# A change to a kernel

A Trainium2 kernel in Tile. Each change is traced through the code before it is run; then its result is given, and at the end why.

## The reference

~~~python
import numpy as np
import jax
import jax.numpy as jnp
def _softmax(x, axis=-1):
    return jax.nn.softmax(x, axis=axis)
def _gelu(x):
    return jax.nn.gelu(x, approximate=True)
def _silu(x):
    return jax.nn.silu(x)
def _sigmoid(x):
    return jax.nn.sigmoid(x)
def _layernorm(x, axis=-1, eps=1e-05):
    m = jnp.mean(x, axis=axis, keepdims=True)
    v = jnp.var(x, axis=axis, keepdims=True)
    return (x - m) / jnp.sqrt(v + eps)
def _scatter_add(tgt, idx, src, axis=0):
    return tgt.at[idx].add(src)
def _segment_sum(src, seg, n):
    return jax.ops.segment_sum(src, seg, n)
kernel_name = 'mk_seq_preln_d1_jaxref_r4_29c9e0'
def setup_inputs(seed: int=0):
    np.random.seed(seed)
    _w = jnp.asarray
    def _L0_attn_setup():
        import jax, jax.numpy as jnp
        import numpy as np
        NUM_HEADS = 16
        def _l2_normalize_complex(z):
            n = jnp.sqrt(jnp.sum(jnp.abs(z) ** 2, axis=-1, keepdims=True))
            return z / n
        key = jax.random.key(seed)
        k1, k2, k3, k4 = jax.random.split(key, 4)
        B, S, D = (4, 1024, 512)
        scale = 1.0 / np.sqrt(D)
        return {'x': jax.random.normal(k1, (B, S, D), dtype=jnp.float32), 'W_q': jax.random.normal(k2, (D, D), dtype=jnp.float32) * scale, 'W_kv': jax.random.normal(k3, (D, D), dtype=jnp.float32) * scale, 'W_o': jax.random.normal(k4, (D, D), dtype=jnp.float32) * scale}
    _L0_attn_in = _L0_attn_setup()
    def _L0_ffn_setup():
        import jax, jax.numpy as jnp
        import numpy as np
        B, S, H, I = (1, 64, 512, 1536)
        def _quantized_matmul(x, w, scale):
            wq = w.astype(jnp.float8_e4m3fn).astype(x.dtype)
            y = jnp.einsum('bsi,io->bso', x, wq)
            return y * scale
        key = jax.random.key(seed)
        ks = jax.random.split(key, 7)
        return {'x': jax.random.normal(ks[0], (B, S, H), dtype=jnp.float32), 'gate_w': jax.random.normal(ks[1], (H, I), dtype=jnp.float32) * 0.02, 'up_w': jax.random.normal(ks[2], (H, I), dtype=jnp.float32) * 0.02, 'down_w': jax.random.normal(ks[3], (I, H), dtype=jnp.float32) * 0.02, 'gate_scale': jax.random.uniform(ks[4], (I,), dtype=jnp.float32, minval=0.5, maxval=1.5), 'up_scale': jax.random.uniform(ks[5], (I,), dtype=jnp.float32, minval=0.5, maxval=1.5), 'down_scale': jax.random.uniform(ks[6], (H,), dtype=jnp.float32, minval=0.5, maxval=1.5)}
    _L0_ffn_in = _L0_ffn_setup()
    _d = {'L0_attn_x': _L0_attn_in['x'], 'L0_attn_W_q': _L0_attn_in['W_q'], 'L0_attn_W_kv': _L0_attn_in['W_kv'], 'L0_attn_W_o': _L0_attn_in['W_o'], 'L0_ffn_gate_w': _L0_ffn_in['gate_w'], 'L0_ffn_up_w': _L0_ffn_in['up_w'], 'L0_ffn_down_w': _L0_ffn_in['down_w'], 'L0_ffn_gate_scale': _L0_ffn_in['gate_scale'], 'L0_ffn_up_scale': _L0_ffn_in['up_scale'], 'L0_ffn_down_scale': _L0_ffn_in['down_scale']}
    _x0 = _d['L0_attn_x']
    _d['L0_attn_x'] = jax.random.normal(jax.random.fold_in(jax.random.key(seed), 1), (4, 512, 512), dtype=_x0.dtype)
    del _x0
    return _d
def reference(L0_attn_x, L0_attn_W_q, L0_attn_W_kv, L0_attn_W_o, L0_ffn_gate_w, L0_ffn_up_w, L0_ffn_down_w, L0_ffn_gate_scale, L0_ffn_up_scale, L0_ffn_down_scale):
    def _L0_attn_ref(x, W_q, W_kv, W_o):
        import jax, jax.numpy as jnp
        import numpy as np
        NUM_HEADS = 16
        def _l2_normalize_complex(z):
            n = jnp.sqrt(jnp.sum(jnp.abs(z) ** 2, axis=-1, keepdims=True))
            return z / n
        B, S, D = x.shape
        H = NUM_HEADS
        hd = D // H
        q = (x @ W_q.T).reshape(B, S, H, hd)
        kv = (x @ W_kv.T).reshape(B, S, H, hd)
        qf = jnp.fft.fft(q, axis=-1)
        kvf = jnp.fft.fft(kv, axis=-1)
        qf = _l2_normalize_complex(qf)
        kvf = _l2_normalize_complex(kvf)
        kvf = jnp.cumsum(kvf, axis=1)
        qv = qf * kvf
        values_hat = jnp.fft.ifft(qv, axis=-1).real.astype(x.dtype)
        values_hat = values_hat.reshape(B, S, D)
        return values_hat @ W_o.T
    def _L0_ffn_ref(x, gate_w, up_w, down_w, gate_scale, up_scale, down_scale):
        import jax, jax.numpy as jnp
        import numpy as np
        B, S, H, I = (1, 64, 512, 1536)
        def _quantized_matmul(x, w, scale):
            wq = w.astype(jnp.float8_e4m3fn).astype(x.dtype)
            y = jnp.einsum('bsi,io->bso', x, wq)
            return y * scale
        gate = jax.nn.silu(_quantized_matmul(x, gate_w, gate_scale))
        up = _quantized_matmul(x, up_w, up_scale)
        fuse = gate * up
        return _quantized_matmul(fuse, down_w, down_scale)
    x = L0_attn_x
    x = x + _L0_attn_ref(_layernorm(x, axis=-1), L0_attn_W_q, L0_attn_W_kv, L0_attn_W_o)
    x = x + _L0_ffn_ref(_layernorm(x, axis=-1), L0_ffn_gate_w, L0_ffn_up_w, L0_ffn_down_w, L0_ffn_gate_scale, L0_ffn_up_scale, L0_ffn_down_scale)
    return x
_drawn_inputs = setup_inputs
def setup_inputs(seed=0):
    import zlib
    import numpy as np
    out = dict(_drawn_inputs(seed))
    spreads = {}
    factors = {}
    for name, (base, spread) in spreads.items():
        noise = np.random.default_rng([zlib.crc32(name.encode()), seed]).standard_normal(out[name].shape)
        drawn = base * np.exp(spread * noise) if base else spread * noise
        out[name] = jnp.asarray(drawn.astype(out[name].dtype))
    for name, factor in factors.items():
        out[name] = (out[name] * factor).astype(out[name].dtype)
    return out
~~~

## The kernel

This version passes the check below.

~~~python
from contextlib import ExitStack
import concourse.bass as bass
import concourse.tile as tile
from concourse import mybir
from concourse._compat import with_exitstack
F32 = mybir.dt.float32
I32 = mybir.dt.int32
AF = mybir.ActivationFunctionType
ALU = mybir.AluOpType
AX = mybir.AxisListType
PSUM = bass.MemoryType.PSUM
P = 128
HD = 32
HK = HD // 2
EPS = 1e-5
E4M3_MIN_NORMAL = 2.0**-6
E4M3_OVERFLOW = 464.0
ROUNDER = 1.5 * 2.0**20
HUGE = 3.0e38
@with_exitstack
def tile_fft_attention_then_fp8_ffn(
    ctx: ExitStack,
    tc: tile.TileContext,
    x: bass.AP,
    w_q: bass.AP,
    w_kv: bass.AP,
    w_oT: bass.AP,
    gate_w: bass.AP,
    up_w: bass.AP,
    down_w: bass.AP,
    gate_scale: bass.AP,
    up_scale: bass.AP,
    down_scale: bass.AP,
    tables: bass.AP,
    out: bass.AP,
):
    nc = tc.nc
    B, S, D = x.shape
    FF = gate_w.shape[1]
    H = D // HD
    KC = D // P
    MC = FF // P
    TC = S // P
    const = ctx.enter_context(tc.tile_pool(name="const", bufs=1))
    work = ctx.enter_context(tc.tile_pool(name="work", bufs=2))
    ps = ctx.enter_context(tc.tile_pool(name="ps", bufs=2, space=PSUM))
    tab = const.tile([P, 5, P], F32, name="tab")
    nc.sync.dma_start(tab, tables)
    fwd, inv, tri, ones, ident = (tab[:, i, :] for i in range(5))
    xt = {}
    def load_x(b, c):
        t = work.tile([P, D], F32, tag="x", name=f"x_{b}_{c}", bufs=3)
        nc.sync.dma_start(t, x[b, c * P : (c + 1) * P, :])
        xt[b, c] = t
    chunks = [(b, c) for b in range(B) for c in range(TC)]
    load_x(*chunks[0])
    wq = const.tile([P, KC, D], F32, name="wq")
    wkv = const.tile([P, KC, D], F32, name="wkv")
    wo = const.tile([P, KC, D], F32, name="wo")
    wg = const.tile([P, KC, FF], F32, name="wg")
    wu = const.tile([P, KC, FF], F32, name="wu")
    wd = const.tile([P, MC, D], F32, name="wd")
    gus = const.tile([P, 2, MC], F32, name="gus")
    dsc = const.tile([P, D], F32, name="dsc")
    nhalf = const.tile([P, 2 * H], F32, name="nhalf")
    nc.gpsimd.memset(nhalf, -0.5)
    setup = tc.tile_pool(name="setup", bufs=3)
    sp = setup.__enter__()
    raw = []
    for i, w in enumerate((w_q, w_kv, w_oT)):
        t = sp.tile([P, KC, D], F32, tag="st", name=f"raw{i}")
        (nc.scalar if i == 1 else nc.sync).dma_start(t, w.rearrange("(k p) n -> p k n", p=P))
        raw.append(t)
    for w, src in ((wg, gate_w), (wu, up_w)):
        for k in range(KC):
            nc.gpsimd.dma_start(w[:, k, :], src[k * P : (k + 1) * P, :])
    for g in range(MC // KC):
        nc.gpsimd.dma_start(
            wd[:, g * KC : (g + 1) * KC, :],
            down_w[g * KC * P : (g + 1) * KC * P, :].rearrange("(k p) n -> p k n", p=P),
        )
    nc.scalar.dma_start(gus[:, 0, :], gate_scale)
    nc.scalar.dma_start(gus[:, 1, :], up_scale)
    nc.scalar.dma_start(dsc, down_scale.partition_broadcast(P))
    for w, r in ((wq, raw[0]), (wkv, raw[1])):
        for i in range(KC):
            pw = ps.tile([P, D], F32, tag="mm", name="pw", bufs=3)
            for j in range(KC):
                nc.tensor.matmul(
                    pw[:, j * P : (j + 1) * P],
                    lhsT=r[:, j, i * P : (i + 1) * P],
                    rhs=fwd,
                    start=True,
                    stop=True,
                )
            nc.scalar.copy(w[:, i, :], pw)
    for j in range(KC):
        pw = ps.tile([P, D], F32, tag="mm", name="pw", bufs=3)
        nc.tensor.matmul(pw, lhsT=inv, rhs=raw[2][:, j, :], start=True, stop=True)
        nc.scalar.copy(wo[:, j, :], pw)
    QN = 512
    def quantize(w):
        t = sp.tile([P, 3, QN], F32, tag="st", name="qt")
        a, m, big = (t[:, i, :] for i in range(3))
        nc.scalar.activation(a, w, AF.Abs)
        nc.gpsimd.tensor_scalar(big, a, E4M3_OVERFLOW, HUGE, ALU.is_gt, ALU.mult)
        nc.vector.tensor_scalar(
            m.bitcast(I32), w.bitcast(I32), 0x7F800000, None, ALU.bitwise_and
        )
        nc.vector.scalar_tensor_tensor(m, m, E4M3_MIN_NORMAL, big, ALU.max, ALU.add)
        nc.vector.scalar_tensor_tensor(a, m, ROUNDER, w, ALU.mult, ALU.add)
        nc.vector.scalar_tensor_tensor(w, m, -ROUNDER, a, ALU.mult, ALU.add)
    to_quantize = [
        w[:, k, n : n + QN] for w in (wg, wu) for k in range(KC) for n in range(0, FF, QN)
    ] + [wd[:, k, :] for k in range(MC)]
    def norm_transpose(src, dst, name):
        st = work.tile([P, 6], F32, tag="st6", name=f"st_{name}")
        nc.vector.bn_stats(st, src)
        mv = work.tile([P, 2], F32, tag="mv", name=f"mv_{name}")
        nc.vector.bn_aggr(mv, st)
        rstd = work.tile([P, 1], F32, tag="rstd", name=f"rstd_{name}")
        nc.gpsimd.tensor_scalar(rstd, mv[:, 1:2], EPS, None, ALU.add)
        nc.gpsimd.tensor_tensor(rstd, rstd, nhalf[:, 0:1], ALU.pow)
        xn = work.tile([P, D], F32, tag="xn", name=f"xn_{name}")
        nc.vector.tensor_scalar(xn, src, mv[:, 0:1], rstd, ALU.subtract, ALU.mult)
        transpose(xn, dst, name)
    def transpose(src, dst, name):
        pt = ps.tile([P, KC, P], F32, tag="tp", name=f"pt_{name}")
        for k in range(KC):
            nc.tensor.transpose(pt[:, k, :], src[:, k * P : (k + 1) * P], ident)
        nc.scalar.copy(dst, pt)
    def heads(t):
        return t.rearrange("p (h f) -> p h f", f=HD)
    yt = {}
    ynT = {}
    def attention(b):
        ynT[b] = work.tile([P, KC, S], F32, tag="ynT", name=f"ynT_{b}")
        before = None
        last = None
        for c in range(TC):
            nm = f"{b}_{c}"
            i = b * TC + c
            if i + 1 < len(chunks):
                load_x(*chunks[i + 1])
            xc = xt.pop((b, c))
            xnT = work.tile([P, KC, P], F32, tag="T", name=f"xnT_{nm}", bufs=3)
            norm_transpose(xc, xnT, f"a{nm}")
            spec = []
            ss = work.tile([P, 2, H], F32, tag="ss", name=f"ss_{nm}")
            for j, w in enumerate((wq, wkv)):
                pq = ps.tile([P, D], F32, tag="mm", name=f"pq{j}_{nm}", bufs=3)
                for k in range(KC):
                    nc.tensor.matmul(
                        pq, lhsT=xnT[:, k, :], rhs=w[:, k, :], start=k == 0, stop=k == KC - 1
                    )
                sq = work.tile([P, D], F32, tag="tmp", name=f"sq{j}_{nm}")
                nc.scalar.activation(sq, pq, AF.Square)
                nc.vector.tensor_reduce(ss[:, j, :], heads(sq), AX.X, ALU.add)
                spec.append(pq)
            rn = work.tile([P, 2, H], F32, tag="rn", name=f"rn_{nm}")
            nc.gpsimd.tensor_tensor(
                rn.rearrange("p a h -> p (a h)"),
                ss.rearrange("p a h -> p (a h)"),
                nhalf,
                ALU.pow,
            )
            qn = work.tile([P, D], F32, tag="qn", name=f"qn_{nm}")
            kn = work.tile([P, D], F32, tag="kn", name=f"kn_{nm}", bufs=3)
            for j, t in enumerate((qn, kn)):
                nc.vector.tensor_tensor(
                    heads(t),
                    heads(spec[j]),
                    rn[:, j, :].unsqueeze(2).to_broadcast([P, H, HD]),
                    ALU.mult,
                )
            yield
            if c == 1:
                before = last
            elif c > 1:
                s = work.tile([P, D], F32, tag="ksum", name=f"ksum_{nm}")
                nc.gpsimd.tensor_tensor(s, before, last, ALU.add)
                before = s
            last = kn
            cum = ps.tile([P, D], F32, tag="mm", name=f"cum_{nm}", bufs=3)
            if c > 0:
                nc.tensor.matmul(cum, lhsT=ones, rhs=before, start=True, stop=False)
            nc.tensor.matmul(cum, lhsT=tri, rhs=kn, start=c == 0, stop=True)
            qv = work.tile([P, D], F32, tag="qv", name=f"qv_{nm}")
            cross = work.tile([P, D], F32, tag="tmp", name=f"cross_{nm}")
            qh, ch, vh, xh = heads(qn), heads(cum), heads(qv), heads(cross)
            nc.vector.tensor_tensor(qv, qn, cum, ALU.mult)
            nc.vector.tensor_tensor(xh[:, :, :HK], qh[:, :, :HK], ch[:, :, HK:], ALU.mult)
            nc.vector.tensor_tensor(xh[:, :, HK:], qh[:, :, HK:], ch[:, :, :HK], ALU.mult)
            nc.gpsimd.tensor_tensor(
                vh[:, :, 1:HK], vh[:, :, 1:HK], vh[:, :, HK + 1 :], ALU.subtract
            )
            nc.gpsimd.tensor_tensor(
                vh[:, :, HK + 1 :], xh[:, :, 1:HK], xh[:, :, HK + 1 :], ALU.add
            )
            yield
            qvT = work.tile([P, KC, P], F32, tag="T", name=f"qvT_{nm}", bufs=3)
            transpose(qv, qvT, f"v{nm}")
            po = ps.tile([P, D], F32, tag="mm", name=f"po_{nm}", bufs=3)
            for k in range(KC):
                nc.tensor.matmul(
                    po, lhsT=qvT[:, k, :], rhs=wo[:, k, :], start=k == 0, stop=k == KC - 1
                )
            y = work.tile([P, D], F32, tag="y", name=f"y_{nm}", bufs=2 * TC)
            nc.vector.tensor_tensor(y, po, xc, ALU.add)
            yt[b, c] = y
            yield
            norm_transpose(y, ynT[b][:, :, c * P : (c + 1) * P], f"f{nm}")
            yield
    def ffn(b):
        yT = ynT.pop(b)
        fused = []
        for m in range(MC):
            pgu = []
            for j, w in enumerate((wg, wu)):
                p = ps.tile([P, S], F32, tag="gu", name=f"gu{j}_{b}_{m}", bufs=3)
                for k in range(KC):
                    nc.tensor.matmul(
                        p,
                        lhsT=w[:, k, m * P : (m + 1) * P],
                        rhs=yT[:, k, :],
                        start=k == 0,
                        stop=k == KC - 1,
                    )
                pgu.append(p)
            g = fp.tile([P, S], F32, tag="g", name=f"g_{b}_{m}", bufs=2)
            nc.scalar.activation(g, pgu[0], AF.Silu, scale=gus[:, 0, m : m + 1])
            f = fp.tile([P, S], F32, tag="f", name=f"f_{b}_{m}", bufs=MC)
            nc.vector.scalar_tensor_tensor(
                f, pgu[1], gus[:, 1, m : m + 1], g, ALU.mult, ALU.mult
            )
            fused.append(f)
            yield
        for c in range(TC):
            pd = ps.tile([P, D], F32, tag="mm", name=f"pd_{b}_{c}", bufs=3)
            for m in range(MC):
                nc.tensor.matmul(
                    pd,
                    lhsT=fused[m][:, c * P : (c + 1) * P],
                    rhs=wd[:, m, :],
                    start=m == 0,
                    stop=m == MC - 1,
                )
            o = fp.tile([P, D], F32, tag="o", name=f"o_{b}_{c}", bufs=2)
            nc.vector.tensor_tensor(o, pd, dsc, ALU.mult)
            nc.gpsimd.tensor_tensor(o, o, yt.pop((b, c)), ALU.add)
            nc.sync.dma_start(out[b, c * P : (c + 1) * P, :], o)
            yield
    steps = 4 * TC
    done = 0
    for n, _ in enumerate(attention(0)):
        upto = len(to_quantize) * (n + 1) // steps
        for w in to_quantize[done:upto]:
            quantize(w)
        done = upto
    setup.__exit__(None, None, None)
    fp = ctx.enter_context(tc.tile_pool(name="ffn", bufs=2))
    for b in range(1, B):
        f = ffn(b - 1)
        for _ in attention(b):
            next(f, None)
        for _ in f:
            pass
    for _ in ffn(B - 1):
        pass
def _tables():
    import numpy as np
    n = np.arange(HD)[:, None]
    k = np.arange(1, HK)[None, :]
    a = 2.0 * np.pi * ((n * k) % HD) / HD
    one, alt = np.ones((HD, 1)), 1.0 - 2.0 * (n % 2)
    rt = 1.0 / np.sqrt(HD)
    fwd = np.concatenate([one * rt, np.cos(a) / 4, alt * rt, np.sin(a) / 4], axis=1)
    inv = np.concatenate([one, np.cos(a), alt, np.sin(a)], axis=1) / HD
    t = np.zeros((P, 5, P), np.float32)
    t[:, 0] = np.kron(np.eye(P // HD), fwd)
    t[:, 1] = np.kron(np.eye(P // HD), inv)
    t[:, 2] = np.triu(np.ones((P, P)))
    t[:, 3] = 1.0
    t[:, 4] = np.eye(P)
    return t
def kernel(**inputs):
    import numpy as np
    import concourse.bacc as bacc
    from concourse.bass_utils import run_bass_kernel_spmd
    def chunked(v):
        return np.ascontiguousarray(np.asarray(v).reshape(-1, P).T)
    given = {k: np.asarray(v) for k, v in inputs.items()}
    sent = {
        "x": given["L0_attn_x"],
        "w_q": given["L0_attn_W_q"],
        "w_kv": given["L0_attn_W_kv"],
        "w_oT": given["L0_attn_W_o"].T,
        "gate_w": given["L0_ffn_gate_w"],
        "up_w": given["L0_ffn_up_w"],
        "down_w": given["L0_ffn_down_w"],
        "gate_scale": chunked(given["L0_ffn_gate_scale"]),
        "up_scale": chunked(given["L0_ffn_up_scale"]),
        "down_scale": given["L0_ffn_down_scale"],
        "tables": _tables(),
    }
    nc = bacc.Bacc("TRN2", target_bir_lowering=False, num_devices=1)
    arrays, args = {}, []
    for name, a in sent.items():
        a = np.ascontiguousarray(a)
        arrays[f"in_{name}"] = a
        args.append(
            nc.dram_tensor(f"in_{name}", a.shape, mybir.dt.from_np(a.dtype), kind="ExternalInput").ap()
        )
    args.append(nc.dram_tensor("out_0", given["L0_attn_x"].shape, F32, kind="ExternalOutput").ap())
    with tile.TileContext(nc) as tc:
        tile_fft_attention_then_fp8_ffn(tc, *args)
    r = run_bass_kernel_spmd(nc, [arrays], core_ids=[0])
    return r.results[0]["out_0"]
~~~

## The check

Each version is built for the chip and then run in the instruction-level simulator with its race detector on. The run must end, and the outputs must be finite and agree with the reference within bounds. A version can fail by a data race, a semaphore race, a deadlock, NaN or inf, wrong values, a read of memory that it has not written, or a refusal by the build. The simulator fills memory that was never written with NaN and refuses most reads of bytes that still belong to an earlier tile. Tile gives a tile its slot at its first write; tiles of one tag take their slots in the order in which the code first writes them, while other ready work may be reordered; a deadlock over slots is found when the kernel is built. The race detector takes semaphore waits and drains, with what follows from them, as order. Queue order serves between TensorE's matmuls and transposes, except in the row-tile case below; on another engine it does not order a compute instruction's write after an earlier compute instruction's read, whatever the distance. It also counts as data races, when nothing orders them, two engines on one PSUM bank and 32-partition quadrant, reads included; two matmuls from different row tiles of one tiling mode into one bank and quadrant; and two Pool instructions in which different Q7 cores both read or both write the same 16 partitions, the cores being counted from each operand's start partition. A wait on an engine's compute instruction covers its earlier compute instructions. Most reads of SBUF or PSUM bytes last written under another tensor's name are refused, padding included.

## Change 1, to the kernel above

~~~diff
--- before.py
+++ after.py
@@ -5,6 +5,7 @@
 from concourse._compat import with_exitstack
 F32 = mybir.dt.float32
 I32 = mybir.dt.int32
+F32R = mybir.dt.float32r
 AF = mybir.ActivationFunctionType
 ALU = mybir.AluOpType
 AX = mybir.AxisListType
@@ -16,6 +17,7 @@
 E4M3_MIN_NORMAL = 2.0**-6
 E4M3_OVERFLOW = 464.0
 ROUNDER = 1.5 * 2.0**20
+DOWN = 2.0**-40
 HUGE = 3.0e38
 @with_exitstack
 def tile_fft_attention_then_fp8_ffn(
@@ -41,50 +43,54 @@
     KC = D // P
     MC = FF // P
     TC = S // P
+    NB = FF // S
     const = ctx.enter_context(tc.tile_pool(name="const", bufs=1))
+    big = ctx.enter_context(tc.tile_pool(name="big", bufs=7))
     work = ctx.enter_context(tc.tile_pool(name="work", bufs=2))
     ps = ctx.enter_context(tc.tile_pool(name="ps", bufs=2, space=PSUM))
+    dram = ctx.enter_context(tc.tile_pool(name="dram", bufs=1, space=bass.MemoryType.DRAM))
+    chunks = [(b, c) for b in range(B) for c in range(TC)]
+    N = len(chunks)
     tab = const.tile([P, 5, P], F32, name="tab")
     nc.sync.dma_start(tab, tables)
     fwd, inv, tri, ones, ident = (tab[:, i, :] for i in range(5))
     xt = {}
-    def load_x(b, c):
-        t = work.tile([P, D], F32, tag="x", name=f"x_{b}_{c}", bufs=3)
+    def load_x(i):
+        b, c = chunks[i]
+        t = work.tile([P, D], F32, tag="x", name=f"x_{b}_{c}", bufs=4)
         nc.sync.dma_start(t, x[b, c * P : (c + 1) * P, :])
-        xt[b, c] = t
-    chunks = [(b, c) for b in range(B) for c in range(TC)]
-    load_x(*chunks[0])
-    wq = const.tile([P, KC, D], F32, name="wq")
-    wkv = const.tile([P, KC, D], F32, name="wkv")
-    wo = const.tile([P, KC, D], F32, name="wo")
-    wg = const.tile([P, KC, FF], F32, name="wg")
-    wu = const.tile([P, KC, FF], F32, name="wu")
-    wd = const.tile([P, MC, D], F32, name="wd")
+        xt[i] = t
+    def big_tile(name, dtype=F32):
+        return big.tile([P, KC, D], dtype, tag="big", name=name)
+    load_x(0)
+    raw = []
+    for i, w in enumerate((w_q, w_kv, w_oT)):
+        t = big_tile(f"raw{i}")
+        (nc.scalar if i == 1 else nc.sync).dma_start(t, w.rearrange("(k p) n -> p k n", p=P))
+        raw.append(t)
+        if i == 1:
+            load_x(1)
     gus = const.tile([P, 2, MC], F32, name="gus")
     dsc = const.tile([P, D], F32, name="dsc")
-    nhalf = const.tile([P, 2 * H], F32, name="nhalf")
-    nc.gpsimd.memset(nhalf, -0.5)
-    setup = tc.tile_pool(name="setup", bufs=3)
-    sp = setup.__enter__()
-    raw = []
-    for i, w in enumerate((w_q, w_kv, w_oT)):
-        t = sp.tile([P, KC, D], F32, tag="st", name=f"raw{i}")
-        (nc.scalar if i == 1 else nc.sync).dma_start(t, w.rearrange("(k p) n -> p k n", p=P))
-        raw.append(t)
-    for w, src in ((wg, gate_w), (wu, up_w)):
-        for k in range(KC):
-            nc.gpsimd.dma_start(w[:, k, :], src[k * P : (k + 1) * P, :])
-    for g in range(MC // KC):
-        nc.gpsimd.dma_start(
-            wd[:, g * KC : (g + 1) * KC, :],
-            down_w[g * KC * P : (g + 1) * KC * P, :].rearrange("(k p) n -> p k n", p=P),
-        )
     nc.scalar.dma_start(gus[:, 0, :], gate_scale)
     nc.scalar.dma_start(gus[:, 1, :], up_scale)
     nc.scalar.dma_start(dsc, down_scale.partition_broadcast(P))
+    nhalf = const.tile([P, 2 * H], F32, name="nhalf")
+    nc.gpsimd.memset(nhalf, -0.5)
+    tri_r = const.tile([P, P], F32R, name="tri_r")
+    ones_r = const.tile([P, P], F32R, name="ones_r")
+    nc.vector.tensor_copy(tri_r, tri)
+    nc.vector.tensor_copy(ones_r, ones)
+    wg = const.tile([P, KC, FF], F32R, name="wg")
+    wu = const.tile([P, KC, FF], F32R, name="wu")
+    wd = const.tile([P, MC, D], F32R, name="wd")
+    y_all = dram.tile([B, TC, P, D], F32, name="y_all")
+    wq = big_tile("wq")
+    wkv = big_tile("wkv")
+    wo = big_tile("wo")
     for w, r in ((wq, raw[0]), (wkv, raw[1])):
         for i in range(KC):
-            pw = ps.tile([P, D], F32, tag="mm", name="pw", bufs=3)
+            pw = ps.tile([P, D], F32, tag="acc", name="pw", bufs=4)
             for j in range(KC):
                 nc.tensor.matmul(
                     pw[:, j * P : (j + 1) * P],
@@ -94,26 +100,44 @@
                     stop=True,
                 )
             nc.scalar.copy(w[:, i, :], pw)
-    for j in range(KC):
-        pw = ps.tile([P, D], F32, tag="mm", name="pw", bufs=3)
-        nc.tensor.matmul(pw, lhsT=inv, rhs=raw[2][:, j, :], start=True, stop=True)
-        nc.scalar.copy(wo[:, j, :], pw)
-    QN = 512
-    def quantize(w):
-        t = sp.tile([P, 3, QN], F32, tag="st", name="qt")
-        a, m, big = (t[:, i, :] for i in range(3))
-        nc.scalar.activation(a, w, AF.Abs)
-        nc.gpsimd.tensor_scalar(big, a, E4M3_OVERFLOW, HUGE, ALU.is_gt, ALU.mult)
+    def fold_wo():
+        for j in range(KC):
+            pw = ps.tile([P, D], F32, tag="acc", name="pw", bufs=4)
+            nc.tensor.matmul(pw, lhsT=inv, rhs=raw[2][:, j, :], start=True, stop=True)
+            nc.scalar.copy(wo[:, j, :], pw)
+    QN = 1024
+    def load_block(w, n):
+        t = big_tile("rawf")
+        if w is down_w:
+            src = w[n * KC * P : (n + 1) * KC * P, :]
+        else:
+            src = w[:, n * D : (n + 1) * D]
+        nc.sync.dma_start(t, src.rearrange("(k p) n -> p k n", p=P))
+        return t
+    def quantize(dst, w):
+        h = QN // D
+        a, m = (work.tile([P, h, D], F32, tag="qt", name=f"qt{i}", bufs=3) for i in range(2))
+        nc.scalar.activation(a, w, AF.Abs, scale=DOWN)
         nc.vector.tensor_scalar(
-            m.bitcast(I32), w.bitcast(I32), 0x7F800000, None, ALU.bitwise_and
-        )
-        nc.vector.scalar_tensor_tensor(m, m, E4M3_MIN_NORMAL, big, ALU.max, ALU.add)
-        nc.vector.scalar_tensor_tensor(a, m, ROUNDER, w, ALU.mult, ALU.add)
-        nc.vector.scalar_tensor_tensor(w, m, -ROUNDER, a, ALU.mult, ALU.add)
-    to_quantize = [
-        w[:, k, n : n + QN] for w in (wg, wu) for k in range(KC) for n in range(0, FF, QN)
-    ] + [wd[:, k, :] for k in range(MC)]
-    def norm_transpose(src, dst, name):
+            m.bitcast(I32), a.bitcast(I32), 0x7F800000, None, ALU.bitwise_and
+        )
+        nc.gpsimd.tensor_scalar(a, a, -E4M3_OVERFLOW * DOWN, HUGE, ALU.add, ALU.mult)
+        nc.vector.scalar_tensor_tensor(m, a, E4M3_MIN_NORMAL * DOWN, m, ALU.max, ALU.max)
+        nc.vector.scalar_tensor_tensor(a, m, ROUNDER / DOWN, w, ALU.mult, ALU.add)
+        nc.vector.scalar_tensor_tensor(dst, m, -ROUNDER / DOWN, a, ALU.mult, ALU.add)
+    def quantizing():
+        h = QN // D
+        for n in range(NB):
+            for dst, src in ((wg, gate_w), (wu, up_w), (wd, down_w)):
+                t = load_block(src, n)
+                for k in range(0, KC, h):
+                    if src is down_w:
+                        to = dst[:, n * KC + k : n * KC + k + h, :]
+                    else:
+                        to = dst[:, k : k + h, n * D : (n + 1) * D]
+                    quantize(to, t[:, k : k + h, :])
+                    yield
+    def norm_transpose(src, name):
         st = work.tile([P, 6], F32, tag="st6", name=f"st_{name}")
         nc.vector.bn_stats(st, src)
         mv = work.tile([P, 2], F32, tag="mv", name=f"mv_{name}")
@@ -123,150 +147,189 @@
         nc.gpsimd.tensor_tensor(rstd, rstd, nhalf[:, 0:1], ALU.pow)
         xn = work.tile([P, D], F32, tag="xn", name=f"xn_{name}")
         nc.vector.tensor_scalar(xn, src, mv[:, 0:1], rstd, ALU.subtract, ALU.mult)
-        transpose(xn, dst, name)
-    def transpose(src, dst, name):
+        return transpose(xn, name)
+    def transpose(src, name):
         pt = ps.tile([P, KC, P], F32, tag="tp", name=f"pt_{name}")
         for k in range(KC):
             nc.tensor.transpose(pt[:, k, :], src[:, k * P : (k + 1) * P], ident)
-        nc.scalar.copy(dst, pt)
+        return pt
     def heads(t):
         return t.rearrange("p (h f) -> p h f", f=HD)
-    yt = {}
-    ynT = {}
-    def attention(b):
-        ynT[b] = work.tile([P, KC, S], F32, tag="ynT", name=f"ynT_{b}")
-        before = None
-        last = None
-        for c in range(TC):
-            nm = f"{b}_{c}"
-            i = b * TC + c
-            if i + 1 < len(chunks):
-                load_x(*chunks[i + 1])
-            xc = xt.pop((b, c))
-            xnT = work.tile([P, KC, P], F32, tag="T", name=f"xnT_{nm}", bufs=3)
-            norm_transpose(xc, xnT, f"a{nm}")
-            spec = []
-            ss = work.tile([P, 2, H], F32, tag="ss", name=f"ss_{nm}")
-            for j, w in enumerate((wq, wkv)):
-                pq = ps.tile([P, D], F32, tag="mm", name=f"pq{j}_{nm}", bufs=3)
-                for k in range(KC):
-                    nc.tensor.matmul(
-                        pq, lhsT=xnT[:, k, :], rhs=w[:, k, :], start=k == 0, stop=k == KC - 1
-                    )
-                sq = work.tile([P, D], F32, tag="tmp", name=f"sq{j}_{nm}")
-                nc.scalar.activation(sq, pq, AF.Square)
-                nc.vector.tensor_reduce(ss[:, j, :], heads(sq), AX.X, ALU.add)
-                spec.append(pq)
-            rn = work.tile([P, 2, H], F32, tag="rn", name=f"rn_{nm}")
-            nc.gpsimd.tensor_tensor(
-                rn.rearrange("p a h -> p (a h)"),
-                ss.rearrange("p a h -> p (a h)"),
-                nhalf,
-                ALU.pow,
-            )
-            qn = work.tile([P, D], F32, tag="qn", name=f"qn_{nm}")
-            kn = work.tile([P, D], F32, tag="kn", name=f"kn_{nm}", bufs=3)
-            for j, t in enumerate((qn, kn)):
-                nc.vector.tensor_tensor(
-                    heads(t),
-                    heads(spec[j]),
-                    rn[:, j, :].unsqueeze(2).to_broadcast([P, H, HD]),
-                    ALU.mult,
-                )
-            yield
-            if c == 1:
-                before = last
-            elif c > 1:
-                s = work.tile([P, D], F32, tag="ksum", name=f"ksum_{nm}")
-                nc.gpsimd.tensor_tensor(s, before, last, ALU.add)
-                before = s
-            last = kn
-            cum = ps.tile([P, D], F32, tag="mm", name=f"cum_{nm}", bufs=3)
-            if c > 0:
-                nc.tensor.matmul(cum, lhsT=ones, rhs=before, start=True, stop=False)
-            nc.tensor.matmul(cum, lhsT=tri, rhs=kn, start=c == 0, stop=True)
-            qv = work.tile([P, D], F32, tag="qv", name=f"qv_{nm}")
-            cross = work.tile([P, D], F32, tag="tmp", name=f"cross_{nm}")
-            qh, ch, vh, xh = heads(qn), heads(cum), heads(qv), heads(cross)
-            nc.vector.tensor_tensor(qv, qn, cum, ALU.mult)
-            nc.vector.tensor_tensor(xh[:, :, :HK], qh[:, :, :HK], ch[:, :, HK:], ALU.mult)
-            nc.vector.tensor_tensor(xh[:, :, HK:], qh[:, :, HK:], ch[:, :, :HK], ALU.mult)
-            nc.gpsimd.tensor_tensor(
-                vh[:, :, 1:HK], vh[:, :, 1:HK], vh[:, :, HK + 1 :], ALU.subtract
-            )
-            nc.gpsimd.tensor_tensor(
-                vh[:, :, HK + 1 :], xh[:, :, 1:HK], xh[:, :, HK + 1 :], ALU.add
-            )
-            yield
-            qvT = work.tile([P, KC, P], F32, tag="T", name=f"qvT_{nm}", bufs=3)
-            transpose(qv, qvT, f"v{nm}")
-            po = ps.tile([P, D], F32, tag="mm", name=f"po_{nm}", bufs=3)
+    def halves(v, hi, lo):
+        nc.scalar.copy(hi, v)
+        nc.vector.tensor_tensor(lo, v, hi.bitcast(F32), ALU.subtract)
+    qns, kns, qvs = {}, {}, {}
+    def spectra(i):
+        b, c = chunks[i]
+        nm = f"{b}_{c}"
+        if i + 2 < N:
+            load_x(i + 2)
+        xnT = work.tile([P, KC, P], F32, tag="T", name=f"xnT_{nm}", bufs=3)
+        nc.scalar.copy(xnT, norm_transpose(xt[i], f"a{nm}"))
+        spec = []
+        ss = work.tile([P, 2, H], F32, tag="ss", name=f"ss_{nm}")
+        for j, w in enumerate((wq, wkv)):
+            pq = ps.tile([P, D], F32, tag="acc", name=f"pq{j}_{nm}", bufs=4)
             for k in range(KC):
                 nc.tensor.matmul(
-                    po, lhsT=qvT[:, k, :], rhs=wo[:, k, :], start=k == 0, stop=k == KC - 1
+                    pq, lhsT=xnT[:, k, :], rhs=w[:, k, :], start=k == 0, stop=k == KC - 1
                 )
-            y = work.tile([P, D], F32, tag="y", name=f"y_{nm}", bufs=2 * TC)
-            nc.vector.tensor_tensor(y, po, xc, ALU.add)
-            yt[b, c] = y
-            yield
-            norm_transpose(y, ynT[b][:, :, c * P : (c + 1) * P], f"f{nm}")
-            yield
-    def ffn(b):
-        yT = ynT.pop(b)
-        fused = []
-        for m in range(MC):
-            pgu = []
-            for j, w in enumerate((wg, wu)):
-                p = ps.tile([P, S], F32, tag="gu", name=f"gu{j}_{b}_{m}", bufs=3)
-                for k in range(KC):
-                    nc.tensor.matmul(
-                        p,
-                        lhsT=w[:, k, m * P : (m + 1) * P],
-                        rhs=yT[:, k, :],
-                        start=k == 0,
-                        stop=k == KC - 1,
-                    )
-                pgu.append(p)
-            g = fp.tile([P, S], F32, tag="g", name=f"g_{b}_{m}", bufs=2)
-            nc.scalar.activation(g, pgu[0], AF.Silu, scale=gus[:, 0, m : m + 1])
-            f = fp.tile([P, S], F32, tag="f", name=f"f_{b}_{m}", bufs=MC)
-            nc.vector.scalar_tensor_tensor(
-                f, pgu[1], gus[:, 1, m : m + 1], g, ALU.mult, ALU.mult
+            sq = work.tile([P, D], F32, tag="tmp", name=f"sq{j}_{nm}")
+            nc.scalar.activation(sq, pq, AF.Square)
+            nc.vector.tensor_reduce(ss[:, j, :], heads(sq), AX.X, ALU.add)
+            spec.append(pq)
+        rn = work.tile([P, 2, H], F32, tag="rn", name=f"rn_{nm}")
+        nc.gpsimd.tensor_tensor(
+            rn.rearrange("p a h -> p (a h)"),
+            ss.rearrange("p a h -> p (a h)"),
+            nhalf,
+            ALU.pow,
+        )
+        qn = work.tile([P, D], F32, tag="qn", name=f"qn_{nm}")
+        kn = work.tile([P, D], F32, tag="kn", name=f"kn_{nm}")
+        for j, t in ((1, kn), (0, qn)):
+            nc.vector.tensor_tensor(
+                heads(t),
+                heads(spec[j]),
+                rn[:, j, :].unsqueeze(2).to_broadcast([P, H, HD]),
+                ALU.mult,
             )
-            fused.append(f)
-            yield
+        kh = work.tile([P, D], F32R, tag="kh", name=f"kh_{nm}")
+        kl = work.tile([P, D], F32R, tag="kl", name=f"kl_{nm}")
+        halves(kn, kh, kl)
+        qns[i] = qn
+        kns[i] = (kn, kh, kl)
+    before = {}
+    def products(i):
+        b, c = chunks[i]
+        nm = f"{b}_{c}"
+        cum = ps.tile([P, D], F32, tag="b", name=f"cum_{nm}")
+        parts = [(tri_r, v) for v in kns[i][1:]]
+        if c > 0:
+            parts = [(ones_r, v) for v in before[i][1:]] + parts
+        for n, (w, v) in enumerate(parts):
+            nc.tensor.matmul(cum, lhsT=w, rhs=v, start=n == 0, stop=n == len(parts) - 1)
+        if c == 0:
+            before[i + 1] = kns[i]
+        elif c + 1 < TC:
+            s = work.tile([P, D], F32, tag="ksum", name=f"ksum_{nm}")
+            nc.gpsimd.tensor_tensor(s, before[i][0], kns[i][0], ALU.add)
+            sh = work.tile([P, D], F32R, tag="sh", name=f"sh_{nm}")
+            sl = work.tile([P, D], F32R, tag="sl", name=f"sl_{nm}")
+            halves(s, sh, sl)
+            before[i + 1] = (s, sh, sl)
+        qn = qns.pop(i)
+        qv = work.tile([P, D], F32, tag="qv", name=f"qv_{nm}")
+        cross = work.tile([P, D], F32, tag="tmp", name=f"cross_{nm}")
+        qh, ch, vh, xh = heads(qn), heads(cum), heads(qv), heads(cross)
+        nc.vector.tensor_tensor(qv, qn, cum, ALU.mult)
+        nc.vector.tensor_tensor(xh[:, :, :HK], qh[:, :, :HK], ch[:, :, HK:], ALU.mult)
+        nc.vector.tensor_tensor(xh[:, :, HK:], qh[:, :, HK:], ch[:, :, :HK], ALU.mult)
+        nc.gpsimd.tensor_tensor(
+            vh[:, :, 1:HK], vh[:, :, 1:HK], vh[:, :, HK + 1 :], ALU.subtract
+        )
+        nc.gpsimd.tensor_tensor(
+            vh[:, :, HK + 1 :], xh[:, :, 1:HK], xh[:, :, HK + 1 :], ALU.add
+        )
+        qvs[i] = qv
+    def project(i):
+        b, c = chunks[i]
+        nm = f"{b}_{c}"
+        qvT = work.tile([P, KC, P], F32, tag="T", name=f"qvT_{nm}", bufs=3)
+        nc.scalar.copy(qvT, transpose(qvs.pop(i), f"v{nm}"))
+        po = ps.tile([P, D], F32, tag="b", name=f"po_{nm}")
+        for k in range(KC):
+            nc.tensor.matmul(
+                po, lhsT=qvT[:, k, :], rhs=wo[:, k, :], start=k == 0, stop=k == KC - 1
+            )
+        y = work.tile([P, D], F32, tag="y", name=f"y_{nm}")
+        nc.vector.tensor_tensor(y, po, xt.pop(i), ALU.add)
+        nc.sync.dma_start(y_all[b, c], y)
+    ys, yhs, yls = {}, {}, {}
+    def load_y(b):
+        ys[b] = big_tile(f"ys_{b}")
+        nc.sync.dma_start(ys[b], y_all[b].rearrange("c p d -> p c d"))
+    def norm_y(b, c):
+        if c == 0:
+            yhs[b] = big_tile(f"yh_{b}", F32R)
+            yls[b] = big_tile(f"yl_{b}", F32R)
+        pt = norm_transpose(ys[b][:, c, :], f"f{b}_{c}")
+        s = slice(c * P, (c + 1) * P)
+        halves(pt, yhs[b][:, :, s], yls[b][:, :, s])
+    def ffn(b, between):
+        yh, yl = yhs.pop(b), yls.pop(b)
+        y = ys.pop(b)
+        fused = {}
+        pd = []
+        for m in range(MC + 1):
+            if m < MC:
+                pgu = []
+                for j, w in enumerate((wg, wu)):
+                    p = ps.tile([P, S], F32, tag="b", name=f"gu{j}_{b}_{m}")
+                    for k in range(KC):
+                        for v in (yh, yl):
+                            nc.tensor.matmul(
+                                p,
+                                lhsT=w[:, k, m * P : (m + 1) * P],
+                                rhs=v[:, k, :],
+                                start=k == 0 and v is yh,
+                                stop=k == KC - 1 and v is yl,
+                            )
+                    pgu.append(p)
+                g = work.tile([P, S], F32, tag="tmp", name=f"g_{b}_{m}")
+                nc.scalar.activation(g, pgu[0], AF.Silu, scale=gus[:, 0, m : m + 1])
+                f = work.tile([P, S], F32, tag="qn", name=f"f_{b}_{m}")
+                nc.vector.scalar_tensor_tensor(
+                    f, pgu[1], gus[:, 1, m : m + 1], g, ALU.mult, ALU.mult
+                )
+                fh = work.tile([P, S], F32R, tag="kh", name=f"fh_{b}_{m}")
+                fl = work.tile([P, S], F32R, tag="kl", name=f"fl_{b}_{m}")
+                halves(f, fh, fl)
+                fused[m] = (fh, fl)
+            if m > 0:
+                for c in range(TC):
+                    if m == 1:
+                        pd.append(ps.tile([P, D], F32, tag="acc", name=f"pd_{b}_{c}", bufs=4))
+                    for v in fused[m - 1]:
+                        nc.tensor.matmul(
+                            pd[c],
+                            lhsT=v[:, c * P : (c + 1) * P],
+                            rhs=wd[:, m - 1, :],
+                            start=m == 1 and v is fused[m - 1][0],
+                            stop=m == MC and v is fused[m - 1][1],
+                        )
+            between(m)
         for c in range(TC):
-            pd = ps.tile([P, D], F32, tag="mm", name=f"pd_{b}_{c}", bufs=3)
-            for m in range(MC):
-                nc.tensor.matmul(
-                    pd,
-                    lhsT=fused[m][:, c * P : (c + 1) * P],
-                    rhs=wd[:, m, :],
-                    start=m == 0,
-                    stop=m == MC - 1,
-                )
-            o = fp.tile([P, D], F32, tag="o", name=f"o_{b}_{c}", bufs=2)
-            nc.vector.tensor_tensor(o, pd, dsc, ALU.mult)
-            nc.gpsimd.tensor_tensor(o, o, yt.pop((b, c)), ALU.add)
+            o = work.tile([P, D], F32, tag="qv", name=f"o_{b}_{c}")
+            nc.vector.tensor_tensor(o, pd[c], dsc, ALU.mult)
+            nc.gpsimd.tensor_tensor(o, o, y[:, c, :], ALU.add)
             nc.sync.dma_start(out[b, c * P : (c + 1) * P, :], o)
-            yield
-    steps = 4 * TC
-    done = 0
-    for n, _ in enumerate(attention(0)):
-        upto = len(to_quantize) * (n + 1) // steps
-        for w in to_quantize[done:upto]:
-            quantize(w)
-        done = upto
-    setup.__exit__(None, None, None)
-    fp = ctx.enter_context(tc.tile_pool(name="ffn", bufs=2))
-    for b in range(1, B):
-        f = ffn(b - 1)
-        for _ in attention(b):
-            next(f, None)
-        for _ in f:
-            pass
-    for _ in ffn(B - 1):
+    quants = quantizing()
+    for i in range(N + 2):
+        if i < N:
+            spectra(i)
+        if i == 0:
+            fold_wo()
+        if i >= 2:
+            project(i - 2)
+        if 1 <= i <= N:
+            products(i - 1)
+        next(quants, None)
+        if i == N - 3:
+            load_y(0)
+        if i >= N - 2:
+            norm_y(0, i - N + 2)
+    for _ in quants:
         pass
+    for b in range(B):
+        def between(m, b=b):
+            if b + 1 < B:
+                if m == 2:
+                    load_y(b + 1)
+                if m >= MC - TC:
+                    if m - MC + TC < TC:
+                        norm_y(b + 1, m - MC + TC)
+        ffn(b, between)
 def _tables():
     import numpy as np
     n = np.arange(HD)[:, None]
~~~

### Trace

1. Diff inventory.
 - Constants: `F32R` and `DOWN` are new.
 - Pools: `big` (7 slots of [P,4,512] fp32) and a DRAM pool; `x` gets 4 slots; `wq`, `wkv`, `wo`, raw weights, `rawf`, `ys`, `yh`, `yl` share tag `big`.
 - `wg`, `wu`, `wd`, `tri_r`, `ones_r` become F32R.
 - PSUM tags become `acc` (4), `tp` (2), `b` (2).
 - `quantize` scales by 2^-40, writes an F32R destination and uses tag `qt` (3).
 - Attention splits into `spectra`, `products`, `project`; y goes through `y_all`.
 - `halves` makes hi/lo pairs.
 - `ffn` keeps four `pd` banks open across m.
 - A new driver of N+2 = 18 trips.

2. Space. PSUM: 4+2+2 = 8 tiles of 2 KiB, exactly 8 banks.
 SBUF per partition:
 - const: tab 2560, gus 96, dsc 2048, nhalf 128, tri_r and ones_r 1024, wg, wu, wd 3×24576 = 73728; sum 79584.
 - big: 7×8192 = 57344.
 - work: x 8192, qt 3×4096 = 12288, xn 4096, T 6144, and ten two-slot tags (tmp, qn, kn, kh, kl, ksum, sh, sl, qv, y) 40960; small ones padded to 32 bytes: st6, mv, rstd 192, ss and rn 512; sum 72384.
 Total 209312. The Trainium skill's SBUF page gives about 208 KiB usable, 212992 bytes. It fits with about 3,500 to spare.

3. Slots of `big`. First writes: raw0-2, wq, wkv, wo (in `fold_wo`, trip 0), then rawf0 as the seventh. raw0-2 are released after the folds, leaving four slots beside wq, wkv, wo. `quantizing` makes 3×3 blocks of two yields, 18 steps for 18 `next` calls; block n loads at trip 2n.
 - Trip 13: rawf6 live, ys_0 loaded.
 - Trip 14: rawf7, then yh_0, with yl_0 following when rawf6 is released. Live: 3+ys+yh+yl+rawf7 = 7.
 - Trip 16: rawf8 can take rawf7's slot after its two quantizes, which need nothing newer.
 - FFN: ys_1, yh_1, yl_1 beside ys_0, yh_0, yl_0 make six, with wq, wkv, wo released after trip 17. Later batches repeat six.
 No tile waits on a later one of its own tag.

4. Tag `x`. At trip i, `load_x(i + 2)` is the fifth live tile against four slots: x_{i-2} is last read by the later `nc.vector.tensor_tensor(y, po, xt.pop(i), ALU.add)` in `project(i-2)`. Does that cycle? `project(i-2)` needs qv_{i-2}, made at trip i-1, and a `y` slot freed by the DMA of y_{i-4}, issued before that load. Nothing in it reads x_{i+2}. The load waits for the add; no cycle.

5. Tag `kn` (2) and `kh`, `kl` (2). `before[i + 1] = kns[i]` at c = 0 keeps kn_0 alive until `products(1)`, written at trip 2 after `spectra(2)`, which writes kn_2 into kn_0's slot. Thus kn_2 waits for `products(1)` to read kn_0, and kh_2, kl_2 for it to read kh_0, kl_0. Does `products(1)` wait for something behind kn_2? It reads kh_1, kl_1, kn_1, qn_1, all from trip 1. Its own first writes:
 - cum_1 in tag `b` follows po_0, which needs qv_0 and wo.
 - tmp: cross_1 follows sq0_2, sq1_2, which come before kn_2 and need only pq_2.
 - ksum, sh, sl, qv are separate tags with free slots.
 PSUM `acc` holds pq0_2, pq1_2 meanwhile, and `products` uses none of it. Tile may place this ready work ahead of kn_2. At c = 1 and 2, ksum s_1 and s_2 occupy two slots; s_2 reads s_1. At c = 3 none is made. qn_2 needs qn_0, read at trip 1. It closes.

6. cumsum values. At c = 0 parts are (tri_r, kh), (tri_r, kl). At c = 1 ones_r times kh_0, kl_0 precede them. At c = 2 the s halves do. `start=n == 0` is on the first only, so the bank's bits are cleared once. hi plus lo carries v; the 1s and 0s of `tri_r` and `ones_r` are exact. Both matmul operands are F32R, and every F32R tile is written as F32R by an ACT or DVE instruction, none by DMA.

7. quantize. a = |w|·2^-40; m takes its exponent bits before GpSimd overwrites a, a tracked write after read. With |w| far below 464, a becomes about -1.3e29, finite; `max(a, 2^-46)` then `max` with m gives max(2^e, 2^-6)·2^-40. Multiplying by ROUNDER·2^40 gives 1.5·2^20·2^e, whose ulp is 2^(e-3): three mantissa bits, as e4m3 requires. The subtraction restores w rounded, exact in a short mantissa. Destinations [P,2,512]: n = 2, k = 2 ends at column 1536 for wg, and at index 12 for wd. Each region is written once before `ffn(0)`. GpSimd touches SBUF only.

8. PSUM sharing. `halves(pt, ...)` reads pt on ScalarE and then VectorE, but the second reads `hi`, so a wait separates them. The PSUM page's rule that ACT and DVE reads of one bank collide is thereby met. pq: Square on ScalarE precedes DVE's read through sq, ss and rn. In `ffn`, pgu[0] and pgu[1] are different banks. VectorE has one PSUM input in `tensor_tensor(lo, v, hi...)`, in `y` and in `f`.

9. ffn loop. m = 0: gate and up only. m = 1: pd[0..3] allocated in the four `acc` banks, fused[0], start on its fh. m = 12: fused[11], stop on fl. Each pd has its own bank, so no `first_mm` clears another group. fh_m needs the slot of fh_{m-2}, released by pd matmuls at trip m-1. `between`: m = 2 loads ys, m = 8..11 give norm indices 0..3, and m = 12 is skipped. yh is complete before the next `ffn`.

10. `y_all`. Chunks 0-3 are written at trips 2-5 by `nc.sync.dma_start(y_all[b, c], y)`; `load_y(0)` is at trip 13, later batches inside ffn. The DMA page says one queue does not order these; y_all is a pool tile, so Tile tracks its accesses and puts a completion wait. Shapes "c p d -> p c d" give [128,4,512], matching `ys`. The last project, chunk 15, is at trip 17, before load_y(3).

11. Forecast. The riskiest accesses are the kn, kh slots held across two trips, closed because `products(1)` waits for nothing behind kn_2, and the DRAM round trip, closed by pool tracking. No fault was followed to a failure. What remains is the narrow space margin and the builder's handling of F32R outputs and bitcasts. A pass is expected.

Verdict before the run: it passes the check (chance of passing: 80 in 100).

### Result

The version passed the check. It also gave the right result on a Trainium2 chip.

## Why change 1 passed

A near version produced NaN or inf:

~~~text
NonfiniteError: qt0_206 has 131072 nonfinite elements, 100%
~~~

From that version to this one:

~~~diff
--- before.py
+++ after.py
@@ -18,4 +18,5 @@
 E4M3_OVERFLOW = 464.0
 ROUNDER = 1.5 * 2.0**20
+DOWN = 2.0**-40
 HUGE = 3.0e38
 @with_exitstack
@@ -117,12 +118,12 @@
         h = QN // D
         a, m = (work.tile([P, h, D], F32, tag="qt", name=f"qt{i}", bufs=3) for i in range(2))
-        nc.scalar.activation(a, w, AF.Abs)
-        nc.gpsimd.tensor_scalar(a, a, -E4M3_OVERFLOW, HUGE, ALU.add, ALU.mult)
+        nc.scalar.activation(a, w, AF.Abs, scale=DOWN)
         nc.vector.tensor_scalar(
-            m.bitcast(I32), w.bitcast(I32), 0x7F800000, None, ALU.bitwise_and
-        )
-        nc.vector.scalar_tensor_tensor(m, a, E4M3_MIN_NORMAL, m, ALU.max, ALU.max)
-        nc.vector.scalar_tensor_tensor(a, m, ROUNDER, w, ALU.mult, ALU.add)
-        nc.vector.scalar_tensor_tensor(dst, m, -ROUNDER, a, ALU.mult, ALU.add)
+            m.bitcast(I32), a.bitcast(I32), 0x7F800000, None, ALU.bitwise_and
+        )
+        nc.gpsimd.tensor_scalar(a, a, -E4M3_OVERFLOW * DOWN, HUGE, ALU.add, ALU.mult)
+        nc.vector.scalar_tensor_tensor(m, a, E4M3_MIN_NORMAL * DOWN, m, ALU.max, ALU.max)
+        nc.vector.scalar_tensor_tensor(a, m, ROUNDER / DOWN, w, ALU.mult, ALU.add)
+        nc.vector.scalar_tensor_tensor(dst, m, -ROUNDER / DOWN, a, ALU.mult, ALU.add)
     def quantizing():
         h = QN // D
~~~

The place where it could most easily have broken is the overflow step in `quantize`. It shifts |w| by the overflow bound and multiplies by `HUGE = 3.0e38`.

In the near version `a` held unscaled |w|. Weights are normal draws times 0.02, so `a - 464` is about -464, and times 3.0e38 that is about -1.4e41, past the fp32 maximum of about 3.4e38. Every element becomes -inf. The message agrees: `qt0_206 has 131072 nonfinite elements, 100%`, and 128 × 2 × 512 is 131072, one whole `qt0` tile. The following `ALU.max` would have replaced -inf by a finite value, but the check refuses inf on the way.

In this version `nc.scalar.activation(a, w, AF.Abs, scale=DOWN)` scales |w| by 2^-40, and `-E4M3_OVERFLOW * DOWN` brings 464 down to 464 × 2^-40, about 4.2e-10. Times 3.0e38 the result is about -1.3e29, finite. `E4M3_MIN_NORMAL * DOWN` and `ROUNDER / DOWN` carry the same power of two, so it cancels exactly. The exponent mask now reads the scaled `a`, so it had to move ahead of the GpSimd instruction that overwrites `a`; Tile orders that write after the read.

The deciding rule, no inf even in an intermediate, comes from the check and the message; the sizes come from the code.

The trace in hindsight. The forecast was right. Step 7 decided it: "about -1.3e29, finite" is the figure that the near version lacks, though the step does not say that an unscaled bound would overflow.

Step 3 says "after trip 17" for wq, wkv, wo; only wo is read then, in `project(15)`. wq and wkv are last read in `spectra(15)`, trip 15. The count of seven is unaffected.

Step 2 recounts to 79584 + 57344 + 72384 = 209312 with about 3,500 spare. Steps 10 and 11 rested on Tile tracking `y_all` and on the builder's handling of F32R and bitcasts; the pass settles both for this build, and the chip run gave the right result.

To carry over. When a mask or clamp is built by multiplying a difference by a huge constant, compute the product for ordinary inputs and compare it with the fp32 maximum, since this check refuses inf even where a later max removes it.
